# Gated cross-attention with a null key, then a mixture-of-experts block

A Trainium2 kernel in raw Bass, and a series of changes to it. Each change is traced through the code, then its result is given.

The kernel runs batches through a software pipeline of `body(b, p, f)` calls, each with 12 slots `c` on PE, ACT and DVE, with a prologue, a two-body `Fori` loop and an unrolled tail. PE forms scores in the PSUM tensor `S` and sums the weighted values in `A`, while `X` serves maxima, queries and output projections. ACT takes exponentials and high fp16 halves, DVE takes low halves, maxima and statistics, Pool normalises the context, and SP issues DMAs and transposes. Every engine is ordered against the others by counting semaphores such as `sim_done`, `hi_done`, `lo_done`, `pv_done` and `a_copied`, whose thresholds are computed from the batch and slot numbers. From the end of the last batch on, the expert layers reuse `S`, `A` and `X`.

## The inputs

The reference program's inputs, by name, type and shape:

~~~text
x: float32 [16, 56, 128]
ctx_1024: float32 [16, 1500, 128]
mask_BxS2_bf1: bool [16, 1500]
g_xattn: float32 [1]
g_ffn: float32 [1]
L0_xattn_ln1_s: float32 [128]
L0_xattn_ln1_b: float32 [128]
L0_xattn_lnc_s: float32 [128]
L0_xattn_lnc_b: float32 [128]
L0_xattn_Wq: float32 [128, 1024]
L0_xattn_Wkv: float32 [128, 2048]
L0_xattn_null_kv: float32 [2, 64]
L0_xattn_Wo: float32 [1024, 128]
L0_xattn_lno_s: float32 [128]
L0_xattn_lno_b: float32 [128]
L0_ffn_wr: float32 [128, 8]
L0_ffn_br: float32 [8]
L0_ffn_w1: float32 [8, 128, 512]
L0_ffn_b1: float32 [8, 512]
L0_ffn_w2: float32 [8, 512, 128]
L0_ffn_b2: float32 [8, 128]
~~~

## The kernel

This version passes the check below. Parts that the changes do not touch are left out, as marked.

~~~python
import concourse.bass as bass
from concourse import mybir
from contextlib import ExitStack
def gated_cross_attention_moe_kernel(nc, x, ctx, mask, cols, rows, Wq, Wkv, Wo, wr, w1, b1, w2, b2,
                                     ident_f32, ident_f16, out):
    fp32, fp16 = mybir.dt.float32, mybir.dt.float16
    ALU = mybir.AluOpType
    ACT = mybir.ActivationFunctionType
    AX = mybir.AxisListType.X
    B, NQ, D = x.shape
    NKEY = ctx.shape[1]
    INNER = Wq.shape[1]
    H = 16
    DH = INNER // H
    NP = H // 2
    E, _, F = w1.shape
    FC = F // 128
    NC = 12
    CK = NKEY // NC
    R = H * NQ
    HR = R // 2
    RT = R // 128
    KC = NC // 3
    KB = KC * CK
    NMX = 3 * RT
    TT = 2 * NQ
    NT = B // 2
    NTOK = B * NQ
    GT = NT // 2
    NG = 2
    GTOK = GT * TT
    HC = NC // 2
    ZC = 8
    PB = 4
    ATT_SCALE = float(H) ** -0.5
    W_SCALE = 64.0
    SHIFT = 10 * 0.6931471805599453
    MASKED = 60000.0
    MASK_BIAS = 1.0e37
# ... lines 40 to 42 left out
    r_dram = nc.dram_tensor("r_scratch", (2, R), fp32, kind="Internal").ap()
    es = ExitStack()
    with es:
        def sb(name, shape, dt=fp32):
            return es.enter_context(nc.sbuf_tensor(name, shape, dt))
        def sem(name):
            return es.enter_context(nc.semaphore(name))
# ... lines 50 to 58 left out
        PP = sb("PP", [128, 2, PB, R], fp16)
# ... lines 60 to 91 left out
        T = sb("T", [D, D])
# ... lines 93 to 102 left out
        M = early[:, 0:H * D].rearrange("p (h d) -> p h d", d=D)
        Wq_s = early[:, 0:INNER]
        Wkv_s = early[:, INNER:3 * INNER]
        NH = 2 * FC * GTOK
# ... lines 107 to 141 left out
        S = es.enter_context(nc.psum_tensor("S", [128, 4, 512], fp32))
        A = es.enter_context(nc.psum_tensor("A", [128, 2, 512], fp32))
        X = es.enter_context(nc.psum_tensor("X", [128, 2, 512], fp32))
# ... lines 145 to 182 left out
        x1_done = sem("x1_done")
        x8_stats = sem("x8_stats")
        x8_small = sem("x8_small")
        xt_in = sem("xt_in")
        xt_ready = sem("xt_ready")
        xt_copied = sem("xt_copied")
        sim_done = sem("sim_done")
        hi_done = sem("hi_done")
        e_done = sem("e_done")
        lo_done = sem("lo_done")
        pv_done = sem("pv_done")
        a_copied = sem("a_copied")
        zth_in = [[sem(f"zth_in_{h_}_{u_}") for h_ in ("first", "second")] for u_ in ("even", "odd")]
        ztl_in = [[sem(f"ztl_in_{h_}_{u_}") for h_ in ("first", "second")] for u_ in ("even", "odd")]
        q_ready = sem("q_ready")
        qhi_done = sem("qhi_done")
        qlo_done = sem("qlo_done")
        null_done = sem("null_done")
        mx_ready = sem("mx_ready")
        mx_red = sem("mx_red")
        mneg_done = sem("mneg_done")
        t7_done = sem("t7_done")
        p0_done = sem("p0_done")
        mt_ready = sem("mt_ready")
        slot_done = sem("slot_done")
# ... lines 208 to 214 left out
        r_done = sem("r_done")
        an_done = sem("an_done")
        y_ready = sem("y_ready")
        y_done = sem("y_done")
# ... lines 219 to 238 left out
        class Chain:
            def __init__(self, s, wait_ge):
                self.sem, self.wait_ge, self.base, self.n = s, wait_ge, 0, 0
            def wait(self):
                self.wait_ge(self.sem, self.base + self.n)
            def link(self, ins):
                ins.then_inc(self.sem, 1)
                self.n += 1
                self.wait()
        def waiter(eng, gate):
            def wait_ge(s, value):
                eng.wait_ge(s, value)
                if not isinstance(value, int):
                    eng.sem_inc(gate, 1)
            return wait_ge
        def ahead(b, c):
            return (b, c + 2) if c + 2 < NC else (b + 1, c + 2 - NC)
        Y_PE, Y_DVE, X1_DVE, XT_PE, XT_ACT = 9, 13, 22, 24, 29
        EXPERTS_SPLIT = {0: (0, 1), 1: (2, 3), B - 2: (4, 5), B - 1: (6, 7)}
        EXPERTS_LOADED = {0: (2, 3), 1: (4, 5), B - 2: (6, 7)}
        def flags(b):
            return dict(main=b >= 0, prep=b + 1 < B, znext=b + 2 < B, load=b + 3 < B,
                        tail=b >= 1, b_ge2=b >= 2, y=b >= 2 and b % 2 == 0, t0y=b >= 3 and b % 2 == 1,
                        prev=b >= 0, wexp=EXPERTS_SPLIT.get(b, ()), wload=EXPERTS_LOADED.get(b, ()),
                        group=b == B - 1)
        STATS = {7: range(0, HC), 8: range(HC, NC)}
        STEADY = [flags(4), flags(5)]
        for f_ in STEADY:
            f_["load"] = True
        def iterate(eng, body, last):
            for b in (-1, 0, 1):
                body(b, b % 2, flags(b))
            with eng.Fori(2, last - 1, 2) as i:
                body(i, 0, STEADY[0])
                body(i + 1, 1, STEADY[1])
            for b in range(last, B):
                body(b, b % 2, flags(b))
        block = es.enter_context(nc.Block())
        @block.sync
        def _(sp):
# ... lines 279 to 291 left out
            def load_expert(e):
                if e >= 2:
                    sp.wait_ge(wsplit, e - 1)
                sp.dma_start(wst[:, e % 2, 0, :], w1[e]).then_inc(ld_we[e % 2], 16)
                sp.dma_start(wst[:, e % 2, 1, :].rearrange("p (f d) -> p f d", d=D),
                             w2[e].rearrange("(f p) d -> p f d", p=128)).then_inc(ld_we[e % 2], 16)
            load_expert(0)
            load_expert(1)
            wait_ge = waiter(sp, sp_gate)
            def move_null(n, p):
                wait_ge(null_done, 2 * n + 2)
                sp.dma_start(mx4[:, p, 3, :], nullrow[0:1, :].rearrange("o (r t) -> o r t", t=RT)).then_inc(null_in, 16)
            def turn(p, half):
                cs = slice(0, ZC) if half == 0 else slice(ZC, NC)
                for z, zT, landed in ((z_hi, zTh, zth_in), (z_lo, zTl, ztl_in)):
                    sp.dma_start_transpose(zT[:, p, cs, :],
                                           z[:, p, cs, :].rearrange("p c d -> p (c d)")).then_inc(landed[p][half], 16)
            def body(b, p, f):
                if f["tail"]:
                    wait_ge(a_copied, b)
                    if f["b_ge2"]:
                        wait_ge(tot_done, b - 1)
                    sp.dma_start(S7[:, :], Af[0:1, :].rearrange("o (r t) -> o r t", t=RT)).then_inc(s7_in, 16)
                if f["load"]:
                    wait_ge(zc_done, b + 2)
                    wait_ge(stats_done, b + 2)
                    sp.dma_start(raw[:, 1 - p], ctx_v[b + 3]).then_inc(ld_ctx[1 - p], 16)
                if f["prep"] and f["main"]:
                    wait_ge(split2_done, b + 2)
                    turn(1 - p, 1)
                if f["tail"]:
                    wait_ge(r_done, b)
                    sp.dma_start(r_dram[0, :].rearrange("(r t) -> r t", t=RT), R7[:, :]).then_inc(r_out, 16)
                    wait_ge(r_out, 16 * b)
                    if f["b_ge2"]:
                        wait_ge(an_done, b - 1)
                    sp.dma_start(Rb[:, :], r_dram[0:1, :].partition_broadcast(128)).then_inc(rb_in, 16)
                if f["znext"]:
                    if f["main"]:
                        wait_ge(sim_done, NC * b + NC)
                    wait_ge(split1_done, b + 3)
                    turn(p, 0)
                    if f["main"]:
                        wait_ge(t7_done, b + 1)
                    move_null(b + 2, p)
                for e in f["wload"]:
                    load_expert(e)
# ... lines 339 to 344 left out
            b = B
            sp.wait_ge(a_copied, b)
            sp.wait_ge(tot_done, b - 1)
            sp.dma_start(S7[:, :], Af[0:1, :].rearrange("o (r t) -> o r t", t=RT)).then_inc(s7_in, 16)
            sp.wait_ge(r_done, b)
            sp.dma_start(r_dram[0, :].rearrange("(r t) -> r t", t=RT), R7[:, :]).then_inc(r_out, 16)
            sp.wait_ge(r_out, 16 * b)
            sp.wait_ge(an_done, b - 1)
            sp.dma_start(Rb[:, :], r_dram[0:1, :].partition_broadcast(128)).then_inc(rb_in, 16)
            for g in range(NG):
# ... lines 355 to 358 left out
        def _(pool):
            wait_ge = waiter(pool, pool_gate)
            ch = Chain(pool_step, wait_ge)
            def ln_small(s, m, r, t1, t2, eps, done=None, gain=1.0):
                n = m.shape[1]
                ch.link(pool.tensor_tensor(t1, s[:, :, 1], s[:, :, 4], ALU.add))
                ch.link(pool.tensor_scalar(m, t1, 0.5, 0.0, ALU.mult, ALU.add))
                ch.link(pool.tensor_tensor(t1, s[:, :, 1], s[:, :, 4], ALU.subtract))
                ch.link(pool.tensor_tensor(t2, t1, t1, ALU.mult))
# ... lines 368 to 373 left out
            def wide(v):
                return v.unsqueeze(2).broadcast_to([CK, NC, D])
            def znorm():
                ln_small(st[:, :, :], mu[:, :], rs[:, :], tmp1[:, :], tmp2[:, :], 1e-6)
            def centre(p):
                ins = pool.tensor_tensor(zf[:, :, :], raw[:, p], wide(mu[:, :]), ALU.subtract)
                ins.then_inc(zc_done, 1)
                return ins
            def scale():
                ch.link(pool.tensor_tensor(zf[:, :, :], zf[:, :, :], wide(rs[:, :]), ALU.mult))
# ... lines 384 to 396 left out
            def normalise(u):
                ch.link(pool.tensor_tensor(An[:, :, :], Af[:, :].rearrange("d (h n) -> d h n", n=NQ),
                                           Rb[:, :].rearrange("d (h n) -> d h n", n=NQ), ALU.mult))
                ch.link(pool.tensor_scalar(Anh[:, :, u, :], An[:, :, :], 1.0, 0.0, ALU.mult, ALU.add))
                pool.tensor_tensor(Anl[:, :, u, :], An[:, :, :], Anh[:, :, u, :], ALU.subtract).then_inc(an_done, 1)
            def total(n, p):
                wait_ge(s7_in, 16 * (n + 1))
                wait_ge(p0_done, n + 1)
                if not (isinstance(n, int) and n < 1):
                    wait_ge(r_done, n)
                pool.tensor_tensor(tot7[:, :], S7[:, :], P07[:, p, :], ALU.add).then_inc(tot_done, 1)
            def null_exponent(n, p):
                wait_ge(mneg_done, n + 1)
                if not (isinstance(n, int) and n < 1):
                    wait_ge(p0_done, n)
                pool.tensor_tensor(t7[:, :], mneg[:, :], mx4[:, p, 3, :], ALU.add).then_inc(t7_done, 1)
            def split_expert(e):
                w = wst[:, e % 2]
                pool.wait_ge(ld_we[e % 2], 32 * (e // 2 + 1))
                ch.link(pool.tensor_scalar(w, w, W_SCALE, 0.0, ALU.mult, ALU.add))
                ch.link(pool.tensor_scalar(wh[:, e], w, 1.0, 0.0, ALU.mult, ALU.add))
                pool.tensor_tensor(wl[:, e], w, wh[:, e], ALU.subtract).then_inc(wsplit, 1)
# ... lines 419 to 430 left out
            def ln_tiles(i, eps, n, gain=1.0):
                pool.wait_ge(x8_stats, i + 1)
                ln_small(st8[:, 0:n, :], mu8[:, 0:n], rs8[:, 0:n], t81[:, 0:n], t82[:, 0:n], eps, x8_small, gain)
# ... lines 434 to 437 left out
            def halves(i, cs):
                pool.wait_ge(xt_copied, i + 1)
                ch.link(pool.tensor_scalar(xTh[:, cs], xT[:, cs], 1.0, 0.0, ALU.mult, ALU.add))
                pool.tensor_tensor(xTl[:, cs], xT[:, cs], xTh[:, cs], ALU.subtract).then_inc(xhl_done, 1)
# ... lines 442 to 447 left out
            def body(b, p, f):
                if f["prep"] and f["main"]:
                    if f["tail"]:
                        wait_ge(pv_done, NC * b)
                        wait_ge(e_done, NC * b)
                    split(b + 1, 1 - p, ZC, split2_done, split2h_done)
                    rows = mbias[:, b + 1, :] if isinstance(b, int) else \
                        mbias[:, :, :].rearrange("p b c -> p (b c)")[:, bass.ds((b + 1) * NC, NC)]
                    pool.tensor_copy(mb[:, 1 - p, :], rows).then_inc(mb_done, 1)
                if f["znext"]:
                    wait_ge(stats_done, b + 3)
                    znorm()
                if f["tail"]:
                    total(b - 1, 1 - p)
                if f["znext"]:
                    wait_ge(split2_done, b + 2)
                    centre(p)
                    wait_ge(zc_done, b + 3)
                    scale()
                if f["group"]:
                    ln_tiles(1, 1e-6, GT)
                    ln_tiles(2, 1e-5, GT)
                if f["tail"]:
                    wait_ge(rb_in, 16 * b)
                    if f["b_ge2"] and p == 1:
                        wait_ge(y_ready, b - 1)
                    normalise(1 - p)
                if f["prep"] and f["main"]:
                    null_exponent(b + 1, 1 - p)
                if f["znext"]:
                    if f["main"]:
                        wait_ge(pv_done, NC * b + ZC)
                    split(b + 2, p, 0, split1_done)
                for e in f["wexp"]:
                    split_expert(e)
            LN_STEPS = 9
            PER = 1 + LN_STEPS + 1 + 2 + 2
# ... lines 485 to 509 left out
            def tiles(v):
                return v.unsqueeze(2).broadcast_to([TT, GT, D])
            def features(v):
                return v.unsqueeze(1).broadcast_to([TT, GT, D])
# ... lines 514 to 518 left out
            ch.link(pool.tensor_tensor(y, y, tiles(gates[:, 0:1].broadcast_to([TT, GT])), ALU.mult))
            pool.tensor_tensor(x1, x1, y, ALU.add).then_inc(x1_done, 1)
            ln_tiles(4, 1e-5, GT)
            pool.wait_ge(x8_small, 5)
# ... lines 523 to 526 left out
        def _(act):
# ... lines 528 to 536 left out
            def xt_copy(i, scale, bias):
                act.wait_ge(xt_ready, i + 1)
                act.activation(xT[:, (i % 2) * GTOK:(i % 2 + 1) * GTOK], (A[:, i] if i < 2 else X[:, 1])[:, 0:GTOK],
                               ACT.Identity, scale=scale, bias=bias).then_inc(xt_copied, 1)
# ... lines 541 to 543 left out
            for s in range(4):
                h0 = 8 * (s // 2) + s % 2
                act.wait_ge(g_ready, s + 1)
                act.activation(Gh[:, h0:h0 + 7:2, :], S[:, s, :].rearrange("p (t d) -> p t d", d=D),
                               ACT.Copy).then_inc(ghi_done, 1)
            def scores_of(c):
                return S[0:CK, 2 * (c % 2):2 * (c % 2) + 2, 0:HR]
            def exps(b, c, p):
                s = scores_of(c)
                act.wait_ge(sim_done, NC * b + c + 1)
                if not (isinstance(b, int) and NC * b + c < PB):
                    act.wait_ge(pv_done, NC * b + c + 1 - PB)
                if c == 0:
                    act.wait_ge(mb_done, b + 1)
                act.activation(s, s, ACT.Exp, bias=mb[:, p, c:c + 1]).then_inc(e_done, 1)
            def exps_hi(b, c):
                act.wait_ge(e_done, NC * b + c + 1)
                act.activation(Ph[:, c % PB, :].rearrange("p (a r) -> p a r", a=2), scores_of(c),
                               ACT.Copy).then_inc(hi_done, 1)
            def value_copy(k):
                h0 = 8 * (k // 2) + k % 2
                act.wait_ge(m_ready, k + 1)
                act.activation(M[:, h0:h0 + 7:2, :], A[:, k % 2, :].rearrange("p (t d) -> p t d", d=D),
                               ACT.Copy, scale=W_SCALE).then_inc(m_copied, 1)
            def queries(n, p, j):
                query_hi(n, p, j, X[:, j, 0:HR])
                if j == 0:
                    act.wait_ge(null_in, 16 * n)
                null_scores(j, X[0:1, j, 0:HR])
            def query_hi(n, p, j, bank):
                act.wait_ge(q_ready, 2 * n + j + 1)
                act.activation(qh[:, p, j * HR:(j + 1) * HR], bank, ACT.Identity,
                               scale=rowmask[:, 0:1], bias=rowbias[:, 0:1]).then_inc(qhi_done, 1)
            def queries_null(n):
                act.wait_ge(null_in, 16 * n)
                act.wait_ge(qlo_done, 2 * n + 2)
                act.activation(nullrow[0:1, :].rearrange("o (a r) -> o a r", a=2), X[0:1, :, 0:HR], ACT.Identity,
                               scale=1.0 / W_SCALE, bias=rowbias[0:1, 0:1]).then_inc(null_done, 2)
            def null_scores(j, row):
                act.activation(nullrow[0:1, j * HR:(j + 1) * HR], row, ACT.Identity,
                               scale=1.0 / W_SCALE, bias=rowbias[0:1, 0:1]).then_inc(null_done, 1)
            def body(b, p, f):
                nb, np_ = b + 1, 1 - p
                for c in range(NC):
                    exp_slot = (f["main"] and c + 2 < NC) or (f["prep"] and c + 2 >= NC)
                    if c == 11 and not f["main"]:
                        queries(b + 2, p, 1)
                    if exp_slot:
                        exps(*ahead(b, c), p if c + 2 < NC else np_)
                    if c == NC - 1 and f["main"] and f["prep"]:
                        a_copy(b, f["tail"])
                    if exp_slot:
                        exps_hi(*ahead(b, c))
                    if c == 7 and f["prep"]:
                        shifts(nb, np_)
                    if c == 9 and f["znext"] and f["main"]:
                        act.wait_ge(sim_done, NC * b + NC)
                        query_hi(b + 2, p, 0, X[:, 0, 0:HR])
                        query_hi(b + 2, p, 1, X[:, 1, 0:HR])
                    if c == 10 and f["znext"] and f["main"]:
                        queries_null(b + 2)
                    if c == 10 and not f["main"]:
                        act.wait_ge(nv_ready, 1)
                        act.activation(NVb[:, :], A[0:TT, 0, 0:D], ACT.Copy).then_inc(m_copied, 1)
                        act.wait_ge(b1_ready, 1)
                        act.activation(b1T[:, :], A[:, 1, 0:E * FC], ACT.Copy).then_inc(b1_copied, 1)
                    if c == 10 and not f["main"]:
                        queries(b + 2, p, 0)
                    if c == 2 and f["main"]:
                        null_weight(b, p)
                    if f["group"] and c == 9:
                        xt_copy(2, 1.0, 0.0)
            def shifts(nb, np_):
                act.wait_ge(mt_ready, nb + 1)
                act.activation(qh[0:1, np_, :].rearrange("o (r t) -> o r t", t=RT),
                               X[0:1, :, :].rearrange("o a r -> o (a r)")[:, 0:R]
                               .rearrange("o (t r) -> o r t", t=RT), ACT.Copy).then_inc(slot_done, 1)
            def null_weight(b, p):
                act.wait_ge(t7_done, b + 1)
                act.activation(P07[:, p, :], t7[:, :], ACT.Exp, bias=shift0[:, 0:1]).then_inc(p0_done, 1)
            def a_copy(b, b_ge1):
                act.wait_ge(pv_done, NC * b + NC)
                if b_ge1:
                    act.wait_ge(an_done, b)
                act.activation(Af[:, :].rearrange("d (a r) -> d a r", a=2), A[:, :, 0:HR],
                               ACT.Copy).then_inc(a_copied, 1)
            value_copy(0)
            for j in range(2):
                query_hi(0, 0, j, S[:, 2 + j, 0:HR])
            for j in range(2):
                null_scores(j, S[0:1, 2 + j, 0:HR])
            for k in range(1, 4):
                value_copy(k)
            act.wait_ge(ld_f, 16 * 4)
            act.activation(gates, gates, ACT.Tanh).then_inc(tanh_done, 1)
            body(-1, 1, flags(-1))
            for b in (0, 1):
                body(b, b % 2, flags(b))
# ... lines 642 to 646 left out
            def hidden(g):
# ... lines 648 to 653 left out
                if n >= 2:
                    act.wait_ge(ye_ready, GT * (n - 1))
                act.activation(gh[:, n % 2, f, :], s, ACT.Copy).then_inc(gh_done, 1)
            def one_hot_copy(g):
                act.wait_ge(ohT_ready, g + 1)
                act.activation(onehT[:, g * GT:(g + 1) * GT, :].rearrange("e t n -> e (t n)"), X[0:E, 1, 0:GTOK],
                               ACT.Copy).then_inc(ohT_copied, 1)
            def bias2_copy(g):
                act.wait_ge(b2_ready, g + 1)
                if g:
                    act.wait_ge(moe_fin, g)
                act.activation(b2s[:, :, :].rearrange("p t d -> p (t d)"), X[0:TT, 1, :],
                               ACT.Copy).then_inc(b2_copied, 1)
            for g in range(NG * E * FC):
                if g == 5:
# ... lines 669 to 679 left out
        def _(dve):
            ch = Chain(dve_step, dve.wait_ge)
            def stats(dst, src, n, done):
                for c in range(n):
                    ins = dve.bn_stats(dst[:, c, :], src[:, c, :])
                ins.then_inc(done, 1)
            def wide8(v, n=NT):
                return v.unsqueeze(2).broadcast_to([TT, n, D])
            def wide12(v):
                return v.unsqueeze(2).broadcast_to([CK, NC, D])
            def apply_norm(i, dst, src, n, done):
                dve.wait_ge(x8_small, i + 1)
                ch.link(dve.tensor_tensor(dst, src, wide8(mu8[:, 0:n], n), ALU.subtract))
                ins = dve.tensor_tensor(dst, dst, wide8(rs8[:, 0:n], n), ALU.mult)
                ch.link(ins) if done is None else ins.then_inc(done, 1)
# ... lines 695 to 702 left out
            def mask_columns():
                dve.wait_ge(ld_m, 16)
                ch.link(dve.tensor_copy(maskf[:, :, :], mask_s[:, :, :]))
                ch.link(dve.tensor_scalar(mbias[:, :, :], maskf[:, :, :], 1.0, MASK_BIAS, ALU.subtract, ALU.mult))
                ch.link(dve.tensor_scalar(mbias[:, :, :], mbias[:, :, :], SHIFT - 2.0, None, ALU.add))
                dve.tensor_scalar(mcol[:, :, :], maskf[:, :, :], 1.0 - MASKED, MASKED, ALU.mult,
                                  ALU.add).then_inc(mask_ready, 1)
            def g_low(s):
                h0 = 8 * (s // 2) + s % 2
                dve.wait_ge(ghi_done, s + 1)
                dve.tensor_tensor(Gl[:, h0:h0 + 7:2, :], S[:, s, :].rearrange("p (t d) -> p t d", d=D),
                                  Gh[:, h0:h0 + 7:2, :], ALU.subtract).then_inc(glo_done, 1)
            def halves():
                dve.wait_ge(xt_copied, 3)
                ch.link(dve.tensor_copy(xTh[:, 0:GTOK], xT[:, 0:GTOK]))
                dve.tensor_tensor(xTl[:, 0:GTOK], xT[:, 0:GTOK], xTh[:, 0:GTOK], ALU.subtract).then_inc(xhl_done, 1)
# ... lines 719 to 733 left out
            dve.wait_ge(wt_copied, 4)
            dve.tensor_scalar(WkT[:, :, 0], WkT[:, :, 0], -1.0, nk_c, ALU.mult, ALU.add).then_inc(fold_k, 1)
            dve.tensor_tensor(zf[:, :, :], raw[:, 0], wide12(mu[:, :]), ALU.subtract).then_inc(zc_done, 1)
            mask_columns()
# ... lines 738 to 754 left out
            def residual(step):
# ... lines 756 to 764 left out
                if step == 3:
                    ch.link(dve.tensor_tensor(y, y, lno_b.unsqueeze(1).broadcast_to([TT, GT, D]), ALU.add))
                if step == 4:
                    dve.wait_ge(tanh_done, 1)
                    ch.link(dve.scalar_tensor_tensor(x_s[:, ts, :], y, gates[:, 0:1], x_s[:, ts, :], ALU.mult, ALU.add))
                if step == 5:
                    stats(st8, x_s[:, ts, :], GT, x8_stats)
            def tokens():
                ts = slice(0, GT)
                dve.wait_ge(x8_small, 3)
                ch.link(dve.tensor_tensor(xn[:, ts, :], x_s[:, ts, :], wide8(mu8[:, 0:GT], GT), ALU.subtract))
                dve.tensor_tensor(xn[:, ts, :], xn[:, ts, :], wide8(rs8[:, 0:GT], GT), ALU.mult).then_inc(xt_in, 1)
            def route(g):
# ... lines 778 to 781 left out
                dve.tensor_tensor(scg, X[0:TT, 1, 0:GT * E].rearrange("p (t e) -> p t e", e=E),
                                  br_r.unsqueeze(1).broadcast_to([TT, GT, E]), ALU.add).then_inc(sc_copied, 1)
                dve.wait_ge(sc_copied, g + 1)
                ch.link(dve.reduce_max(scm[:, ts], scg, AX))
# ... lines 786 to 790 left out
            def sub(b, c):
                k = c % PB
                dve.wait_ge(hi_done, NC * b + c + 1)
                dve.tensor_tensor(Pl[:, k, :].rearrange("p (a r) -> p a r", a=2),
                                  S[0:CK, 2 * (c % 2):2 * (c % 2) + 2, 0:HR],
                                  Ph[:, k, :].rearrange("p (a r) -> p a r", a=2), ALU.subtract).then_inc(lo_done, 1)
            def reciprocals(b):
                dve.wait_ge(tot_done, b + 1)
                dve.reciprocal(R7[:, :], tot7[:, :]).then_inc(r_done, 1)
            def take_y(b, bank):
                dve.wait_ge(y_ready, b)
                dst = y_s[:, :, :].rearrange("p t d -> p (t d)")
                lo_ = (b - 2) * (D // 2)
                v = dst[:, lo_:lo_ + D] if isinstance(b, int) else dst[:, bass.ds(lo_, D)]
                dve.scalar_tensor_tensor(v, X[0:TT, bank, 0:D], 1.0 / W_SCALE, NVb[:, :], ALU.mult,
                                         ALU.add).then_inc(y_done, 2)
            def queries(n, p, j, banks=X, early=False):
                if early:
                    dve.wait_ge(null_done, 2 * n + j + 1)
                else:
                    dve.wait_ge(qhi_done, 2 * n + j + 1)
                low_half(n, p, j, banks)
            def low_half(n, p, j, banks):
                dve.scalar_tensor_tensor(ql[:, p, j * HR:(j + 1) * HR], banks[:, j, 0:HR], rowmask[:, 0:1],
                                         qh[:, p, j * HR:(j + 1) * HR], ALU.mult,
                                         ALU.subtract).then_inc(qlo_done, 1)
            def a_copy(b, b_ge1):
                dve.wait_ge(pv_done, NC * b + NC)
                if b_ge1:
                    dve.wait_ge(an_done, b)
                dve.tensor_copy(Af[:, :].rearrange("d (a r) -> d a r", a=2), A[:, :, 0:HR]).then_inc(a_copied, 1)
            def context_stats(n, p, ks, ld_value):
                if ks[0] == 0:
                    dve.wait_ge(zc_done, n)
                    dve.wait_ge(ld_ctx[p], ld_value)
                for k in ks:
                    ins = dve.bn_stats(st[:, k, :], raw[:, p, k, :])
                if ks[-1] == NC - 1:
                    ins.then_inc(stats_done, 1)
            def reduce(nb, np_, j):
                dve.wait_ge(mx_ready, NMX * nb + j + 1)
                dve.reduce_max(mx4[:, np_].rearrange("q k t -> q (k t)")[:, j:j + 1], X[:, j % 2, 0:KB],
                               AX).then_inc(mx_red, 1)
            def body(b, p, f):
                nb, np_ = b + 1, 1 - p
                for c in range(NC):
                    if f["prep"]:
                        for j in range(3 * c, min(3 * c + 3, NMX)):
                            reduce(nb, np_, j)
                    if c == 6 and f["prep"]:
                        dve.wait_ge(mx_red, NMX * (nb + 1))
                        dve.wait_ge(null_in, 16 * (nb + 1))
                        if f["prev"]:
                            dve.wait_ge(t7_done, nb)
                        dve.tensor_reduce(mneg[:, :], mx4[:, np_].rearrange("q k t -> q t k"), AX, ALU.max,
                                          negate=True).then_inc(mneg_done, 1)
                    if c == 10 and f["znext"] and f["main"]:
                        queries(b + 2, p, 0)
                        queries(b + 2, p, 1)
                    if c == 11 and not f["main"]:
                        queries(b + 2, p, 1, early=True)
                    if c in STATS and f["load"]:
                        context_stats(b + 3, 1 - p, STATS[c], 16 * ((b - p) // 2 + 2 + p) if isinstance(b, int)
                                      else (b - p) * 8 + 32 + 16 * p)
                    if (f["main"] and c + 2 < NC) or (f["prep"] and c + 2 >= NC):
                        sub(*ahead(b, c))
                    if c == 10 and not f["main"]:
                        queries(b + 2, p, 0, early=True)
                    if f["group"]:
                        if c == 0:
                            dve.wait_ge(y_done, NT)
                            stats(st8, y_s[:, 0:GT, :], GT, x8_stats)
                        if 2 <= c <= 4:
                            residual(2 * (c - 2))
                            residual(2 * (c - 2) + 1)
                        if c == 7:
                            tokens()
                        if c == 9:
                            halves()
                        if c == 11:
                            route(0)
                    if c == 4 and f["tail"]:
                        reciprocals(b - 1)
                    if c == NC - 1 and f["y"]:
                        take_y(b, 0)
            queries(0, 0, 0, S[:, 2:4, :], early=True)
            queries(0, 0, 1, S[:, 2:4, :], early=True)
            for b in (-1, 0, 1):
                body(b, b % 2, flags(b))
            n0 = ch.n
            with dve.Fori(2, B - 5, 2) as i:
                body(i, 0, STEADY[0])
                body(i + 1, 1, STEADY[1])
                assert ch.n == n0
            for b in range(B - 4, B):
                body(b, b % 2, flags(b))
            YB = [A[0:TT, 0, 0:D], A[0:TT, 1, 0:D], X[0:TT, 0, 0:D]]
            def gather(n, t):
                k, e = GT * n + t, n % E
                tile = (n // E) * GT + t
                dve.wait_ge(ye_ready, k + 1)
                if e == 0:
                    dve.tensor_scalar(moe[:, tile, :], YB[k % 3], onehs[:, tile, e:e + 1], None,
                                      ALU.mult).then_inc(ye_done, 1)
                else:
                    dve.wait_ge(ye_done, k - GT + 1)
                    dve.scalar_tensor_tensor(moe[:, tile, :], YB[k % 3], onehs[:, tile, e:e + 1], moe[:, tile, :],
                                             ALU.mult, ALU.add).then_inc(ye_done, 1)
            def low(g):
                n, f = divmod(g, FC)
                dve.wait_ge(gh_done, g + 1)
                dve.tensor_tensor(gl[n % 2][:, f, :], S[:, g % 4, 0:GTOK], gh[:, n % 2, f, :],
                                  ALU.subtract).then_inc(gl_done, 1)
            def finish(g):
                ts = slice(g * GT, (g + 1) * GT)
                dve.wait_ge(ye_done, GT * E * (g + 1))
                dve.wait_ge(b2_copied, g + 1)
                dve.tensor_tensor(moe[:, ts, :], moe[:, ts, :], b2s[:, :, :], ALU.add).then_inc(moe_fin, 1)
                dve.wait_ge(moe_fin, g + 1)
                dve.scalar_tensor_tensor(xn[:, ts, :], moe[:, ts, :], gates[:, 1:2], x_s[:, ts, :], ALU.mult,
                                         ALU.add).then_inc(fin_done, 1)
            for g in range(NG * E * FC):
                if g == 2:
                    a_copy(B - 1, True)
                low(g)
                if g >= FC:
# ... lines 917 to 934 left out
        def _(pe):
# ... lines 936 to 955 left out
            def head_product(s, i, lhs, rhs, bank):
                h = 8 * (s // 2) + s % 2 + 2 * i
                r0 = DH * (h % 2)
                return mm(bank[:, i * D:(i + 1) * D], lhs[r0:r0 + DH, h // 2, :], rhs[r0:r0 + DH, h // 2, :],
                          start=True, stop=True)
            def transpose_tokens(i, t0, bank):
                pe.wait_ge(xt_in, i + 1)
                for t in range(GT):
                    ins = pe.transpose(bank[:, t * TT:(t + 1) * TT], xn[:, t0 + t, :], idf[0:TT, 0:TT])
                ins.then_inc(xt_ready, 1)
# ... lines 966 to 992 left out
            def turned(n, p):
                return 16 * ((n - p) // 2 + 1) if isinstance(n, int) else (n - p) * 8 + 16
            def sim(b, c, p):
# ... lines 996 to 1000 left out
                        pe.wait_ge(ztl_in[p][half], turned(b, p))
                if not (isinstance(b, int) and NC * b + c < 2):
                    pe.wait_ge(lo_done, NC * b + c - 1)
                for n, (z, q) in enumerate(((zTh, qh), (zTh, ql), (zTl, qh))):
                    for a in range(2):
                        ins = mm(S[:, 2 * (c % 2) + a, 0:HR], z[:, p, c, :], q[:, p, a * HR:(a + 1) * HR],
                                 start=(n == 0), stop=(n == 2))
                ins.then_inc(sim_done, 1)
            def pv(b, c, p, b_ge1, half):
                if c == 0 and half == 0:
                    if b_ge1:
                        pe.wait_ge(a_copied, b)
                    else:
                        pe.wait_ge(m_copied, 5)
                        pe.wait_ge(m_split, 1)
                        pe.wait_ge(b1_copied, 1)
                k, n = c % PB, 0
                if half == 0:
                    pe.wait_ge(hi_done, NC * b + c + 1)
                for z, q, a in ((zh, Ph, 0), (zh, Ph, 1), (zl, Ph, 0), (zl, Ph, 1), (zh, Pl, 0), (zh, Pl, 1)):
                    if n // 3 == half:
                        if n == 4:
                            pe.wait_ge(lo_done, NC * b + c + 1)
                        ins = mm(A[:, a, 0:HR], z[:, p, c, :], q[:, k, a * HR:(a + 1) * HR],
                                 start=(c == 0 and n < 2), stop=(c == NC - 1 and n >= 4))
                    n += 1
                if half == 1:
                    ins.then_inc(pv_done, 1)
            def queries(n, p, j, n_ge1, banks=X):
                if n_ge1 and j == 0:
                    pe.wait_ge(slot_done, n)
                xh, xl = (v[:, n * NQ:(n + 1) * NQ] if isinstance(n, int) else v[:, bass.ds(n * NQ, NQ)]
                          for v in (xTh, xTl))
                for i in range(H // 2):
                    h = j * (H // 2) + i
                    o = banks[:, j, i * NQ:(i + 1) * NQ]
                    mm(o, Gh[:, h, :], xh, start=True, stop=False)
                    mm(o, Gh[:, h, :], xl, start=False, stop=False)
                    ins = mm(o, Gl[:, h, :], xh, start=False, stop=True)
                ins.then_inc(q_ready, 1)
            def aux(b, p, c, part, f):
                nb, np_ = b + 1, 1 - p
                if c < 7:
                    j = 3 * c + part
                    blk, t = divmod(j, RT)
                    if j == 0:
                        pe.wait_ge(zth_in[np_][0], turned(nb, np_))
                        if f["t0y"]:
                            pe.wait_ge(y_done, b - 1)
                        if f["main"]:
                            pe.wait_ge(qlo_done, 2 * nb + 2)
                            pe.wait_ge(null_done, 2 * nb + 2)
                        else:
                            pe.wait_ge(qhi_done, 2)
                    if j >= 2:
                        pe.wait_ge(mx_red, NMX * nb + j - 1)
                    if j == 2 * RT:
                        pe.wait_ge(zth_in[np_][1], turned(nb, np_))
                    mm(X[:, j % 2, 0:KB].rearrange("p (c k) -> p c k", k=CK), qh[:, np_, t:R:RT],
                       zTh[:, np_, blk * KC:(blk + 1) * KC, 0:CK], start=True, stop=True).then_inc(mx_ready, 1)
                    if not f["main"] and j % 2:
                        value_step(4 + j // 2)
                if c == 7 and not f["main"] and part == 0:
                    value_step(14)
                    value_step(15)
# ... lines 1066 to 1077 left out
            def project(b, bank):
                pe.wait_ge(an_done, b)
                for h in range(H):
                    ah, al = (v[:, h, :, :].rearrange("d u n -> d (u n)") for v in (Anh, Anl))
# ... lines 1082 to 1086 left out
            def body(b, p, f):
                for c in range(NC):
                    scores = f["main"] if c + 2 < NC else f["prep"]
                    experts = f["group"] and c == NC - 1
                    if experts:
                        route(0)
                        pv(b, c, p, f["tail"], 0)
                        up(0)
                        up(1)
                        pv(b, c, p, f["tail"], 1)
                    if scores:
                        sim(*ahead(b, c), p if c + 2 < NC else 1 - p)
                    for part in range(3):
                        if f["prep"]:
                            aux(b, p, c, part, f)
                        if f["main"] and not experts and part < 2:
                            pv(b, c, p, f["tail"], part)
                    if f["group"] and c == 9:
                        transpose_tokens(1, 0, X[:, 1])
                    if experts:
                        up(2)
                        up(3)
                    if c == NC - 1 and f["y"]:
                        if f["znext"]:
                            pe.wait_ge(null_done, 2 * b + 6)
                        else:
                            pe.wait_ge(slot_done, b + 2)
                        project(b, 0)
# ... lines 1115 to 1121 left out
            def one_hot(g):
                pe.wait_ge(oneh_done, g + 1)
                for t in range(GT):
                    ins = pe.transpose(X[0:E, 1, t * TT:(t + 1) * TT], oneh[:, g * GT + t, :], idf[0:TT, 0:TT])
                ins.then_inc(ohT_ready, 1)
            def bias2(g):
                pe.wait_ge(ohT_copied, g + 1)
                for t in range(GT):
                    ins = mm(X[0:TT, 1, t * D:(t + 1) * D], onehT[:, g * GT + t, :], b2_s[:, :],
                             start=True, stop=True)
                ins.then_inc(b2_ready, 1)
# ... lines 1133 to 1147 left out
            YB = [A[0:TT, 0, 0:D], A[0:TT, 1, 0:D], X[0:TT, 0, 0:D]]
            def down(n, t):
                k, e, p = GT * n + t, n % E, n % 2
                if k == 0:
                    pe.wait_ge(a_copied, B)
                if k >= 3:
                    pe.wait_ge(ye_done, k - 2)
# ... lines 1155 to 1175 left out
            LEAD = FC + 1
# ... lines 1177 to 1197 left out
_INS = ['Wq', 'Wkv', 'Wo', 'wr', 'w1', 'b1', 'w2', 'b2']
def kernel(**inputs):
# ... lines 1200 to 1205 left out
    def give(name, a):
        arrays[name] = a
        args.append(nc.dram_tensor(name, a.shape, _mybir.dt.from_np(a.dtype), kind="ExternalInput").ap())
# ... lines 1209 to 1212 left out
    give("cols_dram", _np.stack([inputs["L0_xattn_lnc_s"], inputs["L0_xattn_lnc_b"], inputs["L0_xattn_ln1_s"],
                                 inputs["L0_xattn_ln1_b"], _np.tile(nk, 2), _np.tile(nv, 2)], axis=1))
# ... lines 1215 to 1221 left out
    args.append(nc.dram_tensor("out_dram", (16, 56, 128), _mybir.dt.float32, kind="ExternalOutput").ap())
# ... lines 1223 to 1226 left out
~~~

## The check

Each version is built for the chip and then run in the instruction-level simulator with its race detector on. The run must end, and the outputs must be finite and agree with the reference within bounds. A version can fail by a data race (a PSUM bank conflict among them), a semaphore race, a deadlock, NaN or inf, wrong values, a read of memory that it has not written, or a refusal by the build. The simulator fills memory that was never written with NaN and refuses most reads of bytes that still belong to an earlier tile.

## Change 1, to the kernel above

~~~diff
--- before.py
+++ after.py
@@ -261,7 +261,7 @@
                         tail=b >= 1, b_ge2=b >= 2, y=b >= 2 and b % 2 == 0, t0y=b >= 3 and b % 2 == 1,
                         prev=b >= 0, wexp=EXPERTS_SPLIT.get(b, ()), wload=EXPERTS_LOADED.get(b, ()),
                         group=b == B - 1)
-        STATS = {7: range(0, HC), 8: range(HC, NC)}
+        STATS = {7: range(0, HC), 10: range(HC, NC)}
         STEADY = [flags(4), flags(5)]
         for f_ in STEADY:
             f_["load"] = True
@@ -590,8 +590,6 @@
                         queries(b + 2, p, 1)
                     if exp_slot:
                         exps(*ahead(b, c), p if c + 2 < NC else np_)
-                    if c == NC - 1 and f["main"] and f["prep"]:
-                        a_copy(b, f["tail"])
                     if exp_slot:
                         exps_hi(*ahead(b, c))
                     if c == 7 and f["prep"]:
@@ -611,6 +609,8 @@
                         queries(b + 2, p, 0)
                     if c == 2 and f["main"]:
                         null_weight(b, p)
+                    if c == NC - 1 and f["main"] and f["prep"]:
+                        a_copy(b, f["tail"])
                     if f["group"] and c == 9:
                         xt_copy(2, 1.0, 0.0)
             def shifts(nb, np_):
@@ -809,8 +809,6 @@
                     dve.wait_ge(null_done, 2 * n + j + 1)
                 else:
                     dve.wait_ge(qhi_done, 2 * n + j + 1)
-                low_half(n, p, j, banks)
-            def low_half(n, p, j, banks):
                 dve.scalar_tensor_tensor(ql[:, p, j * HR:(j + 1) * HR], banks[:, j, 0:HR], rowmask[:, 0:1],
                                          qh[:, p, j * HR:(j + 1) * HR], ALU.mult,
                                          ALU.subtract).then_inc(qlo_done, 1)
@@ -844,7 +842,7 @@
                             dve.wait_ge(t7_done, nb)
                         dve.tensor_reduce(mneg[:, :], mx4[:, np_].rearrange("q k t -> q t k"), AX, ALU.max,
                                           negate=True).then_inc(mneg_done, 1)
-                    if c == 10 and f["znext"] and f["main"]:
+                    if c == 9 and f["znext"] and f["main"]:
                         queries(b + 2, p, 0)
                         queries(b + 2, p, 1)
                     if c == 11 and not f["main"]:
@@ -873,8 +871,8 @@
                         reciprocals(b - 1)
                     if c == NC - 1 and f["y"]:
                         take_y(b, 0)
-            queries(0, 0, 0, S[:, 2:4, :], early=True)
-            queries(0, 0, 1, S[:, 2:4, :], early=True)
+            queries(0, 0, 0, S[:, 2:4, :])
+            queries(0, 0, 1, S[:, 2:4, :])
             for b in (-1, 0, 1):
                 body(b, b % 2, flags(b))
             n0 = ch.n
~~~

The change moves the second statistics half to `c == 10`, ACT's `a_copy` behind `exps_hi`, and DVE's steady `queries` to `c == 9`, folds in `low_half`, and makes the startup `queries` wait on `qhi_done`. Two things are to be checked: whether `null_scores` has finished reading `S[:, 2:4]` before `sim` overwrites it, and whether `ql[:, p]` is rewritten only after `sim(b, 11)` has read it.

Each `S[:, s]` is 512 fp32 values, one PSUM bank. At startup ACT runs `query_hi(0, 0, j, S[:, 2 + j, 0:HR])` for both `j`, then `null_scores(j, S[0:1, 2 + j, 0:HR])`, which has no wait of its own. `sim(0, 1)` writes banks 2 and 3 in slot 11 of `body(-1)`. PE gets there behind `mx_red` waits, and DVE issues those `reduce` calls after its startup `queries`. So DVE meets these banks before `sim` does, reading `banks[:, j, 0:HR]` on all 128 partitions.

DVE now waits for `qhi_done` >= 1, which the first `query_hi` satisfies. `null_scores(0, ...)` is still ahead of ACT, on partition 0 of bank 2, and no semaphore separates it from DVE's read of bank 2. `qhi_done` >= 2 leaves bank 3 in the same state. The Trainium skill, "PSUM — Partial Sum Buffer", states that a ScalarE read and a VectorE read of one bank and quadrant collide.

The steady `ql` writes hold: `qhi_done` >= 2b + 5 is raised behind `act.wait_ge(sim_done, NC * b + NC)`. The startup reads of `S` remain unordered.

Verdict: it fails with a data race.

Result: the version failed with a data race.

~~~text
PsumBankConflict: PSUM bank conflict (core 0): Activation READ(S) and the earlier DVE READ(S) both use PSUM bank 2, partitions 0-31, and nothing orders them: the earlier instruction is DVE instruction #62 and engine Activation is only synchronized with DVE instructions through #49. Two engines may not access one 2048-byte PSUM bank within the same 32-partition quadrant at the same time, reads included and whether or not their bytes overlap (here partitions 0-127 on DVE and 0-0 on Activation): the bank is one single-ported RAM per partition and the hardware does not arbitrate. On trn2 the NEFF runs to completion and NRT reports TRAINIUM_NC_ERROR_TYPE_PSUM_COLLISION (NRT_EXEC_COMPLETED_WITH_ERR, code 1004), a colliding read can return corrupted data and a colliding Activation or DVE write is mostly dropped; measured for every pairing of a PE write, an Activation read or write and a DVE read or write in one block, clean across quadrants and across banks. Order the two with a semaphore wait, or put them on different banks. (neuron-cc's scheduler fences such pairs, in a pass concourse does not run; Tile serializes the accesses to each PSUM bank.)
[cut]
~~~

## Change 2, to the kernel above

~~~diff
--- before.py
+++ after.py
@@ -192,6 +192,7 @@
         lo_done = sem("lo_done")
         pv_done = sem("pv_done")
         a_copied = sem("a_copied")
+        a2_copied = sem("a2_copied")
         zth_in = [[sem(f"zth_in_{h_}_{u_}") for h_ in ("first", "second")] for u_ in ("even", "odd")]
         ztl_in = [[sem(f"ztl_in_{h_}_{u_}") for h_ in ("first", "second")] for u_ in ("even", "odd")]
         q_ready = sem("q_ready")
@@ -309,6 +310,7 @@
             def body(b, p, f):
                 if f["tail"]:
                     wait_ge(a_copied, b)
+                    wait_ge(a2_copied, b)
                     if f["b_ge2"]:
                         wait_ge(tot_done, b - 1)
                     sp.dma_start(S7[:, :], Af[0:1, :].rearrange("o (r t) -> o r t", t=RT)).then_inc(s7_in, 16)
@@ -599,7 +601,6 @@
                     if c == 9 and f["znext"] and f["main"]:
                         act.wait_ge(sim_done, NC * b + NC)
                         query_hi(b + 2, p, 0, X[:, 0, 0:HR])
-                        query_hi(b + 2, p, 1, X[:, 1, 0:HR])
                     if c == 10 and f["znext"] and f["main"]:
                         queries_null(b + 2)
                     if c == 10 and not f["main"]:
@@ -625,8 +626,7 @@
                 act.wait_ge(pv_done, NC * b + NC)
                 if b_ge1:
                     act.wait_ge(an_done, b)
-                act.activation(Af[:, :].rearrange("d (a r) -> d a r", a=2), A[:, :, 0:HR],
-                               ACT.Copy).then_inc(a_copied, 1)
+                act.activation(Af[:, 0:HR], A[:, 0, 0:HR], ACT.Copy).then_inc(a_copied, 1)
             value_copy(0)
             for j in range(2):
                 query_hi(0, 0, j, S[:, 2 + j, 0:HR])
@@ -808,17 +808,27 @@
                 if early:
                     dve.wait_ge(null_done, 2 * n + j + 1)
                 else:
-                    dve.wait_ge(qhi_done, 2 * n + j + 1)
+                    dve.wait_ge(qhi_done, n + 3)
                 low_half(n, p, j, banks)
             def low_half(n, p, j, banks):
                 dve.scalar_tensor_tensor(ql[:, p, j * HR:(j + 1) * HR], banks[:, j, 0:HR], rowmask[:, 0:1],
                                          qh[:, p, j * HR:(j + 1) * HR], ALU.mult,
                                          ALU.subtract).then_inc(qlo_done, 1)
+            def query_hi(n, p):
+                dve.wait_ge(q_ready, 2 * n + 2)
+                dve.wait_ge(sim_done, NC * (n - 1))
+                ch.link(dve.tensor_scalar(qh[:, p, HR:R], X[:, 1, 0:HR], rowmask[:, 0:1], rowbias[:, 0:1], ALU.mult,
+                                          ALU.add))
             def a_copy(b, b_ge1):
                 dve.wait_ge(pv_done, NC * b + NC)
                 if b_ge1:
                     dve.wait_ge(an_done, b)
                 dve.tensor_copy(Af[:, :].rearrange("d (a r) -> d a r", a=2), A[:, :, 0:HR]).then_inc(a_copied, 1)
+            def a_half(b, b_ge1):
+                dve.wait_ge(pv_done, NC * b + NC)
+                if b_ge1:
+                    dve.wait_ge(an_done, b)
+                dve.tensor_copy(Af[:, HR:R], A[:, 1, 0:HR]).then_inc(a2_copied, 1)
             def context_stats(n, p, ks, ld_value):
                 if ks[0] == 0:
                     dve.wait_ge(zc_done, n)
@@ -844,9 +854,13 @@
                             dve.wait_ge(t7_done, nb)
                         dve.tensor_reduce(mneg[:, :], mx4[:, np_].rearrange("q k t -> q t k"), AX, ALU.max,
                                           negate=True).then_inc(mneg_done, 1)
+                    if c == NC - 1 and f["main"] and f["prep"]:
+                        a_half(b, f["tail"])
+                    if c == 9 and f["znext"] and f["main"]:
+                        query_hi(b + 2, p)
+                        low_half(b + 2, p, 1, X)
                     if c == 10 and f["znext"] and f["main"]:
                         queries(b + 2, p, 0)
-                        queries(b + 2, p, 1)
                     if c == 11 and not f["main"]:
                         queries(b + 2, p, 1, early=True)
                     if c in STATS and f["load"]:
@@ -877,11 +891,14 @@
             queries(0, 0, 1, S[:, 2:4, :], early=True)
             for b in (-1, 0, 1):
                 body(b, b % 2, flags(b))
-            n0 = ch.n
+            n0, PER = ch.n, 1
             with dve.Fori(2, B - 5, 2) as i:
+                ch.base, ch.n = PER * i - 2 * PER + n0, 0
                 body(i, 0, STEADY[0])
+                assert ch.n == PER
                 body(i + 1, 1, STEADY[1])
-                assert ch.n == n0
+                assert ch.n == 2 * PER
+            ch.base, ch.n = 0, n0 + (B - 6) * PER
             for b in range(B - 4, B):
                 body(b, b % 2, flags(b))
             YB = [A[0:TT, 0, 0:D], A[0:TT, 1, 0:D], X[0:TT, 0, 0:D]]
@@ -1010,6 +1027,7 @@
                 if c == 0 and half == 0:
                     if b_ge1:
                         pe.wait_ge(a_copied, b)
+                        pe.wait_ge(a2_copied, b)
                     else:
                         pe.wait_ge(m_copied, 5)
                         pe.wait_ge(m_split, 1)
~~~

The change moves half of the `qh` computation and half of the `A` evacuation from ACT to DVE, adding `a2_copied` and carrying the `dve_step` chain through the loop. Two things are to be checked: whether the `dve_step` and `qhi_done` wait values match the increments made in every iteration, and whether every reader of `Af` and overwriter of `A` is ordered after both half copies.

`query_hi` on ACT now adds one `qhi_done` per batch from n = 2 on. Batches 0 and 1 gave 4, so batch n ends at n + 3, the value DVE waits for. DVE's `query_hi` adds one `dve_step` link per loop body. The loop runs i = 2, 4, 6, 8, 10: its waits are n0 + i - 1 and n0 + i, consecutive from n0 + 1 to n0 + 10, and `n0 + (B - 6) * PER` resumes at n0 + 10. That link orders the `qh[:, p, HR:R]` write before `low_half(b + 2, p, 1, X)`, and `sim_done` >= 12(b + 1) puts the write behind `sim(b, 11)`.

For batches 0 to 14 ACT copies bank 0 of `A` and DVE bank 1, so their reads cannot collide. `pv` waits for both counts before it overwrites `A`; SP waits for both before the `S7` DMA. `normalise` follows through `s7_in`, `tot_done`, `r_done` and `rb_in`. Both halves wait for `an_done` >= b before rewriting `Af`. Batch 15 keeps DVE's full `a_copy`, which raises `a_copied` from 15 to 16, as `down` and SP's tail require.

Verdict: it passes the check.

Result: the version passed the check.

## Change 3, to the kernel above

~~~diff
--- before.py
+++ after.py
@@ -611,6 +611,8 @@
                         queries(b + 2, p, 0)
                     if c == 2 and f["main"]:
                         null_weight(b, p)
+                    if c == NC - 1 and f["main"] and f["prep"]:
+                        a_copy(b, f["tail"])
                     if f["group"] and c == 9:
                         xt_copy(2, 1.0, 0.0)
             def shifts(nb, np_):
~~~

The change adds a second ACT call of `a_copy(b, f["tail"])` late in slot `c == NC - 1`, keeping the existing call before `exps_hi`. Two things are to be checked: whether each `a_copied` threshold in `pv`, SP and `down` still implies that the copy for its batch has finished, and whether the second call's read of `A` and write of `Af` are ordered against `pv`, the `S7` DMA and `normalise`.

For batches 0 to 14 each `a_copy` call adds 1 to `a_copied`, so batch b now leaves 2b + 1 and then 2b + 2. In `pv` and in SP's `body`, the threshold is b. At b = 1 the first call of batch 0 alone meets it. At b = 2 the two calls of batch 0 already make 2, so `pv(2, 0)` may overwrite `A` before batch 1 is copied. `down` waits for 16, which batch 7 reaches. The thresholds no longer imply the copy.

In slot 11 of `body(0)` both calls write all of `Af`. The second waits for `pv_done` >= 12, already met by the first, and `f["tail"]` is false, so there is no `an_done` wait. Between them stands `exps_hi(1, 1)`, whose `e_done` >= 14 comes from `exps(1, 1)`, issued ahead of the first copy. ACT does not wait for `a_copied` between them, so the two writes of `Af` are unordered.

This pair precedes the false threshold at b = 2, because PE needs `hi_done` from ACT's next body to get there. While `A` is unchanged the pair writes equal values; the early threshold could damage data on a chip too.

Verdict: it fails with a data race.

Result: the version failed with a data race.

~~~text
RaceCondition: Single-core race (core 0)
WRITE(Af) without proper synchronization with prior op WRITE(Af) which is Activation instruction #64, but this WRITE is only synchronized with Activation instructions through #63.
Prior Instruction I-1106 : ACT Activation wait:S[pv_done]>=12 out=[dt.float32@Af_set:[[896, 128], [1, 896]]] in=[dt.float32@A_set:[[1024, 128], [512, 2], [1, 448]], 0, 1, 0] func=ActivationFunctionType.Copy  update:S[a_copied]++1
Current Instruction I-1110 : ACT Activation wait:S[pv_done]>=12 out=[dt.float32@Af_set:[[896, 128], [1, 896]]] in=[dt.float32@A_set:[[1024, 128], [512, 2], [1, 448]], 0, 1, 0] func=ActivationFunctionType.Copy  update:S[a_copied]++1
~~~
